# A change to a kernel

A Trainium2 kernel in raw Bass. Each change is traced through the code before it is run; then its result is given, and at the end why.

## The inputs

The reference program's inputs, by name, type and shape:

~~~text
L0_attn_x: float32 [8, 1024, 512]
L0_attn_Wd_q_w: float32 [512, 256]
L0_attn_Wd_q_b: float32 [256]
L0_attn_Wu_q_w: float32 [256, 512]
L0_attn_Wu_q_b: float32 [512]
L0_attn_Wq_r_w: float32 [256, 512]
L0_attn_Wq_r_b: float32 [512]
L0_attn_Wk_r_w: float32 [512, 512]
L0_attn_Wk_r_b: float32 [512]
L0_attn_Wd_kv_w: float32 [512, 256]
L0_attn_Wd_kv_b: float32 [256]
L0_attn_Wu_k_w: float32 [256, 512]
L0_attn_Wu_k_b: float32 [512]
L0_attn_Wu_v_w: float32 [256, 512]
L0_attn_Wu_v_b: float32 [512]
L0_attn_Wo_w: float32 [512, 512]
L0_attn_Wo_b: float32 [512]
L0_ffn_W_r: float32 [512, 512]
L0_ffn_W_k: float32 [512, 512]
L0_ffn_W_v: float32 [512, 512]
L0_ffn_mu_r: float32 [512]
L0_ffn_mu_k: float32 [512]
~~~

## The kernel

This version passes the check below. Parts that the changes do not touch are left out, as marked.

~~~python
import itertools
from contextlib import ExitStack
import concourse.bass as bass
from concourse import mybir
F32 = mybir.dt.float32
F32R = mybir.dt.float32r
ALU = mybir.AluOpType
ACT = mybir.ActivationFunctionType
AX = mybir.AxisListType.X
B, S, D, H = 8, 1024, 512, 16
DL = 256
HD = D // H
P = 128
FC = D // P
LC = DL // P
HG = P // HD
NG = B * FC
CH = 512
TPC = CH // P
CPB = S // CH
# ... lines 21 to 25 left out
def is_first(c):
    return type(c) is int and c == 0
def fold_block(nc, sem, t, w, att, drams, x_v, x_in, x_loaded, ln):
    (wdq_d, wdkv_d, wuq_d, wqr_d, wuk_d, wuv_d, wkr_d, bdq_d, bdkv_d, buq_d, bqr_d, buk_d, bkr_d, buv_d,
     cos_d, sin_d, ident_d) = drams
    with ExitStack() as ctx:
        def sb(name, shape, dt=F32):
            return ctx.enter_context(nc.sbuf_tensor(name, shape, dt))
# ... lines 34 to 69 left out
        stats, mv, rstd, minus_half = (ln[k] for k in ("stats", "mv", "rstd", "minus_half"))
        ln_step, rstd_done, normed, transposed, xhi_done, xlo_done, half_set = (
# ... lines 72 to 240 left out
NQ = S // CH
QT = CH // P
ROWS = 3 * HD
MR = 4
# ... lines 245 to 249 left out
USE = (tiles(0, 0, HALF_TILES) + tiles(1, 0, UNIT_TILES) + [(0, HALF_TILES, 0)]
       + tiles(1, UNIT_TILES, HALF_TILES) + [(1, HALF_TILES, 0)])
USES = len(USE)
STEPS = USES
ROWS_AT = [USE.index((half, HALF_TILES, 0)) for half in range(2)]
BANK = [(sum(j < HALF_TILES for _, j, _ in USE[:u]) + (USE[u][1] == HALF_TILES)) % MR for u in range(USES)]
# ... lines 256 to 261 left out
def slot_buffers(sb, r, margin=0):
# ... lines 263 to 277 left out
            "bo": sb("bo", [P, D]), "gate3": sb("gate3", [P, D])}
# ... lines 279 to 283 left out
def raw_weights2(sb):
    return [sb("early_inverse", [P, B - 1, SC]), sb("raw_skip2", [P, FC * D - (B - 1) * SC])] + [sb(f"raw_{k}", [P, FC, D]) for k in "kr"]
def mix_start(buffers, small, raw, inverse, own, sem):
    return {
        **{k: buffers[k][:] for k in ("o_hi", "o_lo", "x_in", "bo", "gate3", "relu")},
        "o_in": own("o_in", [P, FC, CH]),
        "w_hi": {k: buffers[f"w_{k}_hi"][:] for k in "ok"},
        "w_lo": {k: buffers[f"w_{k}_lo"][:] for k in "okr"},
        "w_raw": {k: a[:] for k, a in zip("okr", raw)},
        "sums": buffers["relu"][:].rearrange("p r t -> p (r t)")[:, 0:(B - 1) * SC].rearrange("p (b c) -> p b c", b=B - 1),
        "inverse": inverse[:],
        **small,
        "w_loaded": {k: sem(f"w_loaded_{k}") for k in "okrv"},
        "small_loaded": sem("small_loaded"),
        "x_loaded": sem("mix_x_loaded"), "o_loaded": sem("o_loaded"), "inv_loaded": sem("inv_loaded"),
        "o_div": sem("o_div"), "oh_done": sem("oh_done"), "ol_done": sem("ol_done"),
        "w_split_hi": sem("w_split_hi"), "w_split_lo": sem("w_split_lo"),
        "l_loaded": sem("l_loaded"), "inv_done": sem("inv_done"), "inv_stored": sem("inv_stored"),
        "o_stored": [sem(f"o_stored{q}") for q in range(NQ)],
        "l_stored": [sem(f"l_stored{q}") for q in range(NQ)],
    }
def by_batch(a):
    return a.rearrange("(b h) t -> b (h t)", b=B).rearrange("b (p c) -> p b c", p=P)
def load_inverse(sp, mix, inv_d, dst, b, par):
    cs = slice(par * CH, (par + 1) * CH)
    inv_v = inv_d.rearrange("(b g a) t -> b g a t", g=FC, a=HG)
    for a in range(HG):
        sp.dma_start(dst[a * HD:(a + 1) * HD, :, :].bitcast(F32),
                     inv_v[b, :, a, cs].rearrange("(o g) t -> o g t", o=1).broadcast_to([HD, FC, CH])
                     ).then_inc(mix["inv_loaded"], 16)
def load_heads(sp, mix, o_d, b, par):
    o_v = o_d.rearrange("(b g) p t -> b p g t", g=FC)
    sp.dma_start(mix["o_in"][:], o_v[b, :, :, par * CH:(par + 1) * CH]).then_inc(mix["o_loaded"], 16)
def load_group(sp, att, scratch, n, r):
    qh_d, ql_d, kh_d, kl_d, v_d = scratch
    for part, src in enumerate((qh_d, ql_d, qh_d)):
        for qc in range(NQ):
            sp.dma_start(att["q"][r][part * HD:(part + 1) * HD, qc, :, :].bitcast(F32),
                         src[n, :, qc * CH:(qc + 1) * CH].rearrange("(a p) t -> p a t", p=HD)).then_inc(att["loaded"][r], 16)
    for part, src in enumerate((kh_d, kh_d, kl_d)):
        sp.dma_start(att["k"][r][part * HD:(part + 1) * HD, :, :].bitcast(F32),
                     src[n].rearrange("(a p) t -> p a t", p=HD)).then_inc(att["loaded"][r], 16)
    sp.dma_start(att["v"][r][:], v_d[n]).then_inc(att["v_loaded"][r], 16)
def max_product(nc, pe, att, banks, ident, m, r, loads, u):
    half, j, kc = USE[u]
    bank = banks[BANK[u]]
    if EARLIER[u] >= 0 or not is_first(m):
        pe.wait_ge(att["m_read"], m * USES + EARLIER[u] + 1)
    if j == HALF_TILES:
        pe.wait_ge(att["m_rows"], m * 2 + half + 1)
        nc.tensor.transpose(bank[0:HALF_TILES, 0:P], att["row_max"][:, half, :], ident[:]).then_inc(att["m_scored"], 1)
        return
    if u == 0:
        pe.wait_ge(att["loaded"][r], 16 * LOADS * loads)
# ... lines 338 to 340 left out
def max_reduce(nc, dve, att, banks, m, u):
    half, j, kc = USE[u]
    bank = banks[BANK[u]]
    part_max, row_max, neg_max = att["part_max"], att["row_max"], att["neg_max"]
    dve.wait_ge(att["m_scored"], m * USES + u + 1)
# ... lines 346 to 360 left out
def project_block(nc, sem, held, t, w, x_v, x_in, x_loaded, ln, att, grouped, scratch):
# ... lines 362 to 366 left out
    RING = 4
# ... lines 368 to 371 left out
    with ExitStack() as ctx:
        def sb(name, shape, dt=F32):
            return ctx.enter_context(nc.sbuf_tensor(name, shape, dt))
# ... lines 375 to 377 left out
        stats, mv, rstd, minus_half = (ln[k] for k in ("stats", "mv", "rstd", "minus_half"))
# ... lines 379 to 387 left out
        rotated_too = ctx.enter_context(nc.psum_tensor("ps_rotated", [P, 2, CH], F32))
        ps_t = [turned[:, i, :] for i in range(TR)]
        ps_r = rotated_too[:, 0, :]
        ps_m = [two[:, i, :] for two in (turned, rotated_too) for i in range(2)]
        ps_p = [ctx.enter_context(nc.psum_tensor(f"ps_p{i}", [P, CH], F32)) for i in range(RING)]
        ln_step, rstd_done, normed, transposed, xhi_done, xlo_done = (
# ... lines 394 to 590 left out
        def _(dve):
            def statistics(c, par, loads):
                dve.wait_ge(x_loaded[par], 16 * loads)
                x = x_in[par]
                for s in range(TPC):
                    v = nc.vector.bn_stats(stats[:, s, :], x[:, s, :])
                v.then_inc(ln_step, 1)
                dve.wait_ge(ln_step, c * 3 + 1)
                dve.sem_inc(held, 1)
                for s in range(TPC):
                    v = nc.vector.bn_aggr(mv[:, s, :], stats[:, s, :])
                v.then_inc(ln_step, 1)
                dve.wait_ge(ln_step, c * 3 + 2)
                nc.vector.tensor_scalar(rstd[:, :], mv[:, :, 1], EPS, None, ALU.add).then_inc(ln_step, 1)
# ... lines 605 to 687 left out
def attend_block(nc, sem, held, t, att, scratch, o_d, l_s, inv_d, slot2, mix, x_v, wo_d, wr_d, wk_d, bo_d, mur_d, muk_d):
    KB = 2
    ROUNDS = KT // KB
    UNITS = NQ * ROUNDS
    UT = KB * HG
    TILES = UNITS * UT
    SR = 3
    PR = 3
# ... lines 696 to 698 left out
    RUN = TILES + NQ
    L_AT = 2 * UT
    HALF_RUN = ROUNDS * UT + 1
    assert RUN % SR == 0 and R3 * UNITS % PR == 0
    def is_last(n):
        return type(n) is int and n == NG - 1
    def place(e):
        return e + (e >= L_AT) + (e >= L_AT + ROUNDS * UT)
    def l_place(n, qc):
        return RUN if is_last(n) and qc == NQ - 1 else L_AT + (qc + 1) * HALF_RUN
    def taken(n, v):
# ... lines 710 to 715 stand in the diff
        l_d = l_s.rearrange("(n a) t -> n a t", a=HG)
        ctx.enter_context(nc.sbuf_tensor("slot1_place", [P, SLOT], F32, side="right"))
        group_views(att, slot2)
        qs, ks, vt, ones = att["q"], att["k"], att["v"], att["ones"]
        loaded, v_loaded, m_scored, m_read, m_stacked = (att[k] for k in ("loaded", "v_loaded", "m_scored", "m_read", "m_stacked"))
        probs = sb("probs", [P, PR, KB, HG, CH])
        pairs = sb("pairs", [P, ROUNDS, HG, CH])
        o_sb = sb("o_sb", [P, NQ, CH])
        l_sb = sb("l_sb", [P, NQ, CH])
# ... lines 725 to 730 stand in the diff
        pv_done = sem("pv_done")
        pair_done = sem("pair_done")
# ... lines 733 to 738 left out
        def rounds(step):
            for n in range(NG):
                step(n // R3, n % R3, n)
        @block.sync
        def _(sp):
            def store_o(n, qc):
                sp.wait_ge(o_out, n * NQ + qc + 1)
                sp.sem_inc(held, 1)
                sp.dma_start(o_d[n, :, qc * CH:(qc + 1) * CH], o_sb[:, qc, :]).then_inc(o_stored[qc], 16)
            def store_l(n, qc):
                sp.wait_ge(exped, taken(n, l_place(n, qc)))
                sp.sem_inc(held, 1)
                sp.dma_start(l_d[n, :, qc * CH:(qc + 1) * CH], l_sb[0:P - HD + 1:HD, qc, :]).then_inc(l_stored[qc], 16)
            def load_weight(k, src):
                sp.dma_start(mix["w_raw"][k], src.rearrange("(c p) n -> p c n", p=P)).then_inc(mix["w_loaded"][k], 16)
# ... lines 754 to 761 left out
            def first_chunk_of_the_mix():
                load_weight("o", wo_d)
# ... lines 764 to 777 stand in the diff
                    load_group(sp, att, scratch, n + 2, (r + 2) % R3)
                elif n + 2 == NG:
                    weights_of_the_mix()
                else:
                    first_chunk_of_the_mix()
# ... lines 783 to 795 stand in the diff
            for r in range(1, R3):
                sp.dma_start(ks[r][ROWS:ROWS + 1, :, :].bitcast(F32),
                             ks[0][ROWS:ROWS + 1, :, :].bitcast(F32)).then_inc(rows_set, 16)
            rounds(step)
            store_o(NG - 1, 1)
            store_l(NG - 1, 1)
        SPREAD = [[1] * UT + [0] for _ in range(UNITS)]
        SPREAD[ROUNDS][UT] = 1
        SPREAD[UNITS - 1][UT] = 1
# ... lines 805 to 810 stand in the diff
                v = place(u * UT + x)
                if u == 0 and x == 0 and type(n) is int and n == 1:
# ... lines 813 to 821 stand in the diff
                if u == 0:
                    pe.wait_ge(v_loaded[r], 16 * (i + 1))
                if w == 0 and not (is_first(n) and qc == 0):
                    pe.wait_ge(o_out, n * NQ + qc)
                pe.wait_ge(exped, taken(n, place(u * UT + UT - 1)))
                for k in range(KB):
                    kt = w * KB + k
                    for a in range(HG):
                        m = nc.tensor.matmul(ps_o[a * HD:(a + 1) * HD, :], vt[r][:, kt, a * HD:(a + 1) * HD],
                                             probs[:, (r * UNITS + u) % PR, k, a, :], start=kt == 0, stop=kt == KT - 1)
# ... lines 832 to 838 stand in the diff
                    elif k == 0:
                        pe.wait_ge(joined, 16 * (n * NQ + qc + 1))
# ... lines 841 to 852 stand in the diff
                        nc.tensor.matmul(l[a * HD:(a + 1) * HD, :], ones[:, :], pairs[:, w, a, :], start=w == 0, stop=False)
                pv(n, i, r, UNITS - 1)
                for k in range(KB):
                    for a in range(HG):
                        m = nc.tensor.matmul(l[a * HD:(a + 1) * HD, :], ones[:, :], probs[:, (r * UNITS + UNITS - 1) % PR, k, a, :],
# ... lines 858 to 884 left out
        def _(act):
            def take_o(n, qc):
                act.wait_ge(pv_done, n * UNITS + (qc + 1) * ROUNDS)
                if not is_first(n):
                    act.wait_ge(o_stored[qc], 16 * n)
                nc.scalar.copy(o_sb[:, qc, :], ps_o[:, :]).then_inc(o_out, 1)
            def take_l(n, qc):
                v = l_place(n, qc)
# ... lines 893 to 899 stand in the diff
                        take_o(n, 0)
                    if u == ROUNDS + 2:
                        take_l(n, 0)
                    if u == 1 and not is_first(n):
                        take_o(n - 1, 1)
                    if u == 2 and not is_first(n):
                        take_l(n - 1, 1)
                    if u >= PR or not is_first(n):
                        act.wait_ge(pv_done, n * UNITS + u - PR + 1)
                        qc, w = divmod(u - PR, ROUNDS)
# ... lines 910 to 916 stand in the diff
                    take_l(n, 1)
            rounds(step)
        @block.gpsimd
        def _(pool):
            def step(i, r, n):
                if is_last(n):
                    return
                for u in range(UNITS):
                    qc, w = divmod(u, ROUNDS)
                    h = n * NQ + qc
# ... lines 927 to 935 left out
                    pool.wait_ge(exped, taken(n, place(u * UT + UT - 1)))
                    nc.gpsimd.tensor_tensor(pairs[:, w, :, :], probs[:, (r * UNITS + u) % PR, 0, :, :], probs[:, (r * UNITS + u) % PR, 1, :, :],
                                            ALU.add).then_inc(pair_done, 1)
                    if w == 1:
                        pool.wait_ge(pair_done, h * ADDS + 2)
                        nc.gpsimd.dma_start(pairs[:, 1, :, :], pairs[:, 0, :, :], accum_op=ALU.add).then_inc(joined, 16)
                    if w == 3:
                        pool.wait_ge(pair_done, h * ADDS + 4)
                        nc.gpsimd.tensor_tensor(pairs[:, 3, :, :], pairs[:, 2, :, :], pairs[:, 3, :, :],
                                                ALU.add).then_inc(pair_done, 1)
            rounds(step)
        @block.vector
        def _(dve):
            def step(i, r, n):
                def weight_high(k):
                    dve.wait_ge(mix["w_loaded"][k], 16)
                    nc.vector.tensor_copy(mix["w_hi"][k], mix["w_raw"][k]).then_inc(mix["w_split_hi"], 1)
                def weight_low(k, split):
                    dve.wait_ge(mix["w_split_hi"], split)
                    nc.vector.tensor_tensor(mix["w_lo"][k], mix["w_raw"][k], mix["w_hi"][k], ALU.subtract).then_inc(mix["w_split_lo"], 1)
                def pair(u):
                    qc, w = divmod(u, ROUNDS)
                    h = n * NQ + qc
                    if w == 0 and qc == 0:
                        dve.wait_ge(joined, 16 * h)
                        dve.wait_ge(pair_done, h * ADDS)
                    elif w == 0:
                        dve.wait_ge(joined_last, 1)
                    elif w == 1:
                        dve.wait_ge(sum_done, (h - 1) * SUMS + 1)
                    elif w == 3:
                        dve.wait_ge(sum_done, h * SUMS)
                    dve.wait_ge(exped, taken(n, place(u * UT + UT - 1)))
                    nc.vector.tensor_tensor(pairs[:, w, :, :], probs[:, (r * UNITS + u) % PR, 0, :, :], probs[:, (r * UNITS + u) % PR, 1, :, :],
                                            ALU.add).then_inc(pair_done, 1)
                def pair_onto(w, h, done):
                    dve.wait_ge(pair_done, h * ADDS + w + 1)
                    nc.vector.tensor_tensor(pairs[:, w, :, :], pairs[:, w - 1, :, :], pairs[:, w, :, :], ALU.add).then_inc(done, 1)
# ... lines 974 to 979 left out
                pair(0)
                pair(1)
                pair_onto(1, n * NQ, joined_last)
                pair(2)
                dve.wait_ge(mix["inv_stored"], 16)
                weight_high("o")
                pair(3)
# ... lines 987 to 1001 stand in the diff
def mix_block(nc, sem, held, t, mix, x_v, o_d, l_d, inv_d, wv_d, out_d):
    RELU = 2
    with ExitStack() as ctx:
        def sb(name, shape, dt=F32):
            return ctx.enter_context(nc.sbuf_tensor(name, shape, dt))
        w_hi = {**mix["w_hi"], **{k: sb(f"mix_w_{k}_hi", [P, FC, D], F32R)[:] for k in "rv"}}
        w_lo = {**mix["w_lo"], "v": sb("mix_w_v_lo", [P, FC, D], F32R)[:]}
        bo, mu_r, mu_k, x_in = mix["bo"], mix["mu_r"], mix["mu_k"], mix["x_in"]
        o_in, o_hi, o_lo = mix["o_in"], mix["o_hi"], mix["o_lo"]
        xk_hi = sb("xk_hi", [P, FC, CH], F32R)
        xk_lo = sb("xk_lo", [P, FC, CH], F32R)
        xr_hi = sb("xr_hi", [P, FC, CH], F32R)
        xr_lo = sb("xr_lo", [P, FC, CH], F32R)
        ka_hi = sb("ka_hi", [P, FC, CH], F32R)
        ka_lo = sb("ka_lo", [P, FC, CH], F32R)
        xs = [sb(f"xs{i}", [P, TPC, D]) for i in range(2)]
# ... lines 1018 to 1024 stand in the diff
        xT = [sb(f"xT{i}", [P, FC, CH + 1]) for i in range(2)]
        stats, mv, rstd, minus_half = (mix[k] for k in ("stats", "mv", "rstd", "minus_half"))
        ps_t = [ctx.enter_context(nc.psum_tensor(f"mix_t{i}", [P, CH], F32)) for i in range(FC)]
        ps_p = [ctx.enter_context(nc.psum_tensor(f"mix_p{i}", [P, CH], F32)) for i in range(TPC)]
        w_loaded, small_loaded, w_split_hi, w_split_lo = (mix[k] for k in ("w_loaded", "small_loaded", "w_split_hi", "w_split_lo"))
        l_loaded, inv_done, inv_stored = (mix[k] for k in ("l_loaded", "inv_done", "inv_stored"))
        x_loaded, o_loaded, inv_loaded = (mix[k] for k in ("x_loaded", "o_loaded", "inv_loaded"))
        o_div, oh_done, ol_done = (mix[k] for k in ("o_div", "oh_done", "ol_done"))
        xb_done = sem("xb_done")
        wo_done = sem("wo_done")
        x1_done = sem("x1_done")
        ln_step = sem("mix_ln_step")
# ... lines 1037 to 1052 left out
        xrh_done = sem("xrh_done")
        xrl_done = sem("xrl_done")
# ... lines 1055 to 1062 left out
        gated = sem("gated")
        out_done = sem("out_done")
# ... lines 1065 to 1073 stand in the diff
            with eng.Fori(1, last_i) as i:
                body(i, False)
# ... lines 1076 to 1089 stand in the diff
            def body(i, last):
                for par in range(CPB):
                    c = i * CPB + par
                    if not last:
                        sp.wait_ge(wo_done, c * TPC + 2 * TPC)
                        sp.sem_inc(held, 1)
# ... lines 1096 to 1101 stand in the diff
                        for s in range(TPC):
                            sp.wait_ge(out_done, c * TPC + s + 1)
# ... lines 1104 to 1112 left out
        def _(pe):
# ... lines 1114 to 1123 left out
            def project(c):
                pe.wait_ge(ol_done, c + 1)
                for s in range(TPC):
                    if type(c) is not int or c >= 2:
                        pe.wait_ge(gated, (c - 2) * TPC + s + 1)
                    by_token(s, o_hi, o_lo, "o").then_inc(wo_done, 1)
# ... lines 1130 to 1137 left out
            def body(i, last):
                for par in range(CPB):
                    c = i * CPB + par
                    more = not (last and par == CPB - 1)
                    if more:
# ... lines 1143 to 1149 stand in the diff
                        else:
                            pe.wait_ge(gated, (c - 1) * TPC + g + 1)
                        gs = slice(g * P, (g + 1) * P)
# ... lines 1153 to 1166 stand in the diff
            pe.wait_ge(w_split_lo, 1)
            project(0)
# ... lines 1169 to 1171 left out
        def _(act):
            def weights_high(k):
                act.wait_ge(w_loaded[k], 16)
                nc.scalar.copy(w_hi[k], w_raw[k]).then_inc(w_split_hi, 1)
            def o_high(c):
                act.wait_ge(o_div, c + 1)
                if not is_first(c):
                    act.wait_ge(wo_done, c * TPC)
                nc.scalar.copy(o_hi[:], o_in[:]).then_inc(oh_done, 1)
            def x_T(c, par, batch):
                for f in range(FC):
# ... lines 1183 to 1189 left out
                    nc.scalar.copy(xT[par][:, f, 1:CH + 1], ps_t[f][:, :]).then_inc(xT_done, 1)
# ... lines 1191 to 1200 left out
            def highs(c):
# ... lines 1202 to 1208 left out
                nc.scalar.copy(xr_hi[:], diff[:]).then_inc(xrh_done, 1)
            def body(i, last):
                for par in range(CPB):
                    c = i * CPB + par
                    more = not (last and par == CPB - 1)
                    def square_hi(g):
# ... lines 1215 to 1217 left out
                        nc.scalar.copy(ka_hi[:, g, :], relu[:, g % RELU, :]).then_inc(kah_done, 1)
                    for g in range(FC):
# ... lines 1220 to 1222 left out
                        nc.scalar.activation(relu[:, g % RELU, :], ps_p[g][:, :], ACT.Relu).then_inc(relu_done, 1)
# ... lines 1224 to 1226 left out
                    for s in range(TPC):
                        act.wait_ge(r_done, c * TPC + s + 1)
                        if s == 0 and not is_first(c):
                            act.wait_ge(out_stored, 32 * c)
                        nc.scalar.activation(gate[s], ps_p[s][:, :], ACT.Sigmoid).then_inc(gate_done, 1)
                    if more:
                        x_T(c + 1, 1 - par, i + par)
                        if not (last and par == CPB - 2):
                            o_high(c + 2)
                        if last and par == CPB - 2:
# ... lines 1237 to 1247 stand in the diff
        def _(pool):
            nc.gpsimd.memset(xT[0][:, :, 0:1], 0.0).then_inc(zero_done, 1)
# ... lines 1250 to 1252 left out
            def inv_std(c):
                pool.wait_ge(ln_step, c * 3 + 3)
                nc.gpsimd.tensor_tensor(rstd[:, :], rstd[:, :], minus_half[:, :], ALU.pow).then_inc(rstd_done, 1)
            def divide(c):
                pool.wait_ge(o_loaded, 16 * (c + 1))
                pool.wait_ge(inv_loaded, 16 * HG * (c + 1))
                nc.gpsimd.tensor_tensor(o_in[:], o_in[:], o_lo[:].bitcast(F32), ALU.mult).then_inc(o_div, 1)
            def o_low(c):
                pool.wait_ge(oh_done, c + 1)
                nc.gpsimd.tensor_tensor(o_lo[:], o_in[:], o_hi[:], ALU.subtract).then_inc(ol_done, 1)
# ... lines 1263 to 1269 stand in the diff
                    pool.wait_ge(xr_done, c)
                pool.sem_inc(held, 1)
                nc.gpsimd.tensor_copy(xT[1][:, :, 0:1], xT[0][:, :, CH:CH + 1]).then_inc(edge_done, 1)
            def body(i, last):
                for par in range(CPB):
# ... lines 1275 to 1278 left out
                    for g in range(FC):
                        pool.wait_ge(relu_done, c * FC + g + 1)
                        nc.gpsimd.tensor_tensor(relu[:, g % RELU, :], relu[:, g % RELU, :], relu[:, g % RELU, :],
                                                ALU.mult).then_inc(sq_done, 1)
# ... lines 1283 to 1292 left out
                    for s in range(TPC):
                        pool.wait_ge(gated, c * TPC + s + 1)
                        nc.gpsimd.tensor_tensor(gate[s], gate[s], xs[par][:, s, :], ALU.add).then_inc(out_done, 1)
# ... lines 1296 to 1307 stand in the diff
            def weights_low(n):
# ... lines 1309 to 1326 stand in the diff
                    v = nc.vector.bn_aggr(mv[:, s, :], stats[:, s, :])
                v.then_inc(ln_step, 1)
                dve.wait_ge(ln_step, c * 3 + 2)
                nc.vector.tensor_scalar(rstd[:, :], mv[:, :, 1], EPS, None, ALU.add).then_inc(ln_step, 1)
            def normalise(c, par):
                x = xs[par]
                dve.wait_ge(rstd_done, c + 1)
                if not is_first(c):
                    dve.wait_ge(transposed, c * FC)
                for s in range(TPC):
                    v = nc.vector.tensor_scalar(xn[:, s, :], x[:, s, :], mv[:, s, 0:1], rstd[:, s:s + 1],
# ... lines 1338 to 1346 stand in the diff
                if par == 0:
                    dve.wait_ge(zero_done, 1)
# ... lines 1349 to 1351 left out
                nc.vector.tensor_tensor(diff[:], cur, prev, ALU.subtract).then_inc(diff_done, 1)
                dve.wait_ge(diff_done, c + 1)
                for f in range(FC):
                    v = nc.vector.scalar_tensor_tensor(mixed[:, f, :], diff[:, f, :], mu_k[:, f:f + 1], prev[:, f, :],
# ... lines 1356 to 1359 left out
                for f in range(FC):
                    if f in (0, 2):
                        free_bank(1 + f // 2)
                    v = nc.vector.scalar_tensor_tensor(diff[:, f, :], diff[:, f, :], mu_r[:, f:f + 1], prev[:, f, :],
                                                       ALU.mult, ALU.add)
                v.then_inc(xr_done, 1)
                free_bank(3)
            def quarter_shift(c, par, seen, free_bank=lambda s: None):
                mix_k, x, before = xT[1 - par][:, :, 1:CH + 1], xT[par][:, :, 1:CH + 1], xT[par][:, :, 0:CH]
                def low(f):
                    dve.wait_ge(*((xkh_done, c + 1) if f == FC - 1 else (quarter_hi, seen + f + 1)))
                    nc.vector.tensor_tensor(xk_lo[:, f, :], mix_k[:, f, :], xk_hi[:, f, :],
# ... lines 1372 to 1378 stand in the diff
                for f in range(FC):
                    dve.wait_ge(xT_done, c * FC + f + 1)
                    nc.vector.tensor_tensor(diff[:, f, :], x[:, f, :], before[:, f, :],
                                            ALU.subtract).then_inc(diff_done if f == FC - 1 else quarter_diff, 1)
                    dve.wait_ge(*((diff_done, c + 1) if f == FC - 1 else (quarter_diff, seen + f + 1)))
                    nc.vector.scalar_tensor_tensor(mix_k[:, f, :], diff[:, f, :], mu_k[:, f:f + 1], before[:, f, :],
                                                   ALU.mult, ALU.add).then_inc(xk_done if f == FC - 1 else quarter_mixed, 1)
                    if f >= 1:
                        low(f - 1)
                        free_bank(f - 1)
                low(FC - 1)
                for f in range(FC):
                    v = nc.vector.scalar_tensor_tensor(diff[:, f, :], diff[:, f, :], mu_r[:, f:f + 1], before[:, f, :],
                                                       ALU.mult, ALU.add)
                v.then_inc(xr_done, 1)
                free_bank(FC - 1)
# ... lines 1395 to 1415 stand in the diff
                        dve.wait_ge(v_done, c * TPC + s + 1)
# ... lines 1417 to 1445 stand in the diff
    def scratch(name, shape, dt):
        return nc.dram_tensor(name, shape, dt, kind="Internal").ap()
    qk = [scratch(n, (B, FC, P, S), F32) for n in ("q_hi_scratch", "q_lo_scratch", "k_hi_scratch", "k_lo_scratch")]
    v_s = scratch("v_scratch", (B, FC, P, KT, P), F32)
    o_s = scratch("o_scratch", (NG, P, S), F32)
    l_s = scratch("l_scratch", (NG * HG, S), F32)
    inv_s = scratch("inv_scratch", (NG * HG, S), F32)
    x_v = x.rearrange("b (h s p) d -> b h p s d", h=CPB, p=P)
    with ExitStack() as ctx:
        def sem(name):
            return ctx.enter_context(nc.semaphore(name))
        held = sem("held")
        def lasting(name, shape, dt=F32):
            return ctx.enter_context(nc.sbuf_tensor(name, shape, dt))
# ... lines 1460 to 1474 left out
            "loaded": [sem(f"stack_loaded{r}") for r in range(R3)],
# ... lines 1476 to 1478 left out
            "m_read": sem("m_read"),
# ... lines 1480 to 1485 left out
        with ExitStack() as early:
            def sb(name, shape, dt=F32):
                return early.enter_context(nc.sbuf_tensor(name, shape, dt))
# ... lines 1489 to 1496 left out
            x_in = [early.enter_context(nc.sbuf_tensor(f"x_in{i}", [P, TPC, D], F32, side="right")) for i in range(CPB)]
            early.enter_context(nc.sbuf_tensor("slot1_rest", [P, SLOT - CPB * TPC * D], F32, side="right"))
            x_loaded = [sem(f"x_loaded{i}") for i in range(CPB)]
            ln = {
                "xT_hi": [sb("xT_hi0", [P, FC, CH], F32R)], "xT_lo": [sb("xT_lo0", [P, FC, CH], F32R)],
                "stats": sb("ln_stats", [P, TPC, 6]), "mv": sb("ln_mv", [P, TPC, 2]),
                "rstd": sb("ln_rstd", [P, TPC]), "minus_half": sb("ln_minus_half", [P, TPC]),
                "turned": early.enter_context(nc.psum_tensor("ps_turned", [P, TR, CH], F32)),
                **{k: sem(k) for k in ("ln_step", "rstd_done", "normed", "transposed", "xhi_done", "xlo_done", "half_set")},
# ... lines 1506 to 1511 left out
        mix = mix_start({**mix0, **mix_buffers2(lasting)}, small, raw0[2:] + raw2[2:], raw2[0], lasting, sem)
# ... lines 1513 to 1515 left out
def kernel(**inputs):
# ... lines 1517 to 1519 left out
    def given(name):
# ... lines 1521 to 1552 left out
~~~

## The check

Each version is built for the chip and then run in the instruction-level simulator with its race detector on. The run must end, and the outputs must be finite and agree with the reference within bounds. A version can fail by a data race, a semaphore race, a deadlock, NaN or inf, wrong values, a read of memory that it has not written, or a refusal by the build. The simulator fills memory that was never written with NaN and refuses most reads of bytes that still belong to an earlier tile.

## Change 1, to the kernel above

~~~diff
--- before.py
+++ after.py
@@ -710,6 +710,10 @@
         if is_first(n):
             return v + (v < L_AT)
         return n * RUN + v
+    def in_last(n, v):
+        if is_last(n):
+            return v
+        return v - RUN if n == NG - 2 and v >= RUN else None
     with ExitStack() as ctx:
         def sb(name, shape, dt=F32):
             return ctx.enter_context(nc.sbuf_tensor(name, shape, dt))
@@ -725,6 +729,11 @@
         ps_s = [ctx.enter_context(nc.psum_tensor(f"ps_s{i}", [P, CH], F32)) for i in range(SR)]
         ps_m = [ctx.enter_context(nc.psum_tensor(f"ps_m{i}", [P, CH], F32)) for i in range(MR)]
         ps_o = ctx.enter_context(nc.psum_tensor("ps_o", [P, CH], F32))
+        wide = ps_s + ps_m
+        WR = SR + MR
+        def bank(n, v):
+            w = in_last(n, v)
+            return ps_s[v % SR] if w is None else wide[w % WR]
         rows_set = sem("rows_set")
         scored = sem("scored")
         exped = sem("exped")
@@ -764,14 +773,17 @@
                 for q in range(NQ):
                     sp.wait_ge(o_stored[q], 16 * FC)
                 load_heads(sp, mix, o_d, 0, 0)
+                sp.wait_ge(mix["inv_stored"], 16)
+                load_inverse(sp, mix, inv_d, mix["o_lo"], 0, 0)
+                load_inverse(sp, mix, inv_d, mix["w_hi"]["k"], 0, 1)
                 sp.dma_start(mix["bo"], bo_d.rearrange("(a n) -> a n", a=1).broadcast_to([P, D])).then_inc(mix["small_loaded"], 16)
                 sp.dma_start(mix["x_in"], x_v[0, 0]).then_inc(mix["x_loaded"], 16)
             def first_inverse_of_the_mix():
                 sp.wait_ge(mix["inv_done"], 1)
                 sp.dma_start(by_batch(inv_d)[:, 0:B - 1, :], mix["inverse"]).then_inc(mix["inv_stored"], 16)
-                sp.wait_ge(mix["inv_stored"], 16)
-                load_inverse(sp, mix, inv_d, mix["o_lo"], 0, 0)
             def step(i, r, n):
+                if is_last(n):
+                    first_inverse_of_the_mix()
                 if not is_first(n):
                     sp.wait_ge(pv_done, n * UNITS)
                 if n + 2 < NG:
@@ -783,13 +795,14 @@
                 if not is_first(n):
                     store_o(n - 1, 1)
                     store_l(n - 1, 1)
-                if is_last(n):
-                    first_inverse_of_the_mix()
-                else:
+                if not is_last(n):
                     stack_max(sp, held, att, n + 1, (r + 1) % R3, 0)
                 store_o(n, 0)
                 store_l(n, 0)
-                if not is_last(n):
+                if is_last(n):
+                    sp.wait_ge(mix["ol_done"], 1)
+                    load_heads(sp, mix, o_d, 0, 1)
+                else:
                     stack_max(sp, held, att, n + 1, (r + 1) % R3, 1)
             for s in att["v_stored"]:
                 sp.wait_ge(s, 16 * B * CPB)
@@ -805,6 +818,17 @@
         assert sum(map(sum, SPREAD)) == STEPS
         @block.tensor
         def _(pe):
+            def bank_free(n, v):
+                w = in_last(n, v)
+                if w is None:
+                    if v >= SR or not is_first(n):
+                        pe.wait_ge(exped, taken(n, v - SR))
+                elif w < SR:
+                    pe.wait_ge(exped, taken(NG - 1, w - SR))
+                elif w < WR:
+                    pe.wait_ge(m_read, NG * USES)
+                else:
+                    pe.wait_ge(exped, taken(NG - 1, w - WR))
             def scores(n, r, u, x):
                 qc, w = divmod(u, ROUNDS)
                 a, kt = x % HG, w * KB + x // HG
@@ -813,9 +837,8 @@
                     pe.wait_ge(rows_set, 16 * (R3 - 1))
                 if w == 0 and x == 0:
                     pe.wait_ge(m_stacked[qc], 16 * (n + 1))
-                if v >= SR or not is_first(n):
-                    pe.wait_ge(exped, taken(n, v - SR))
-                nc.tensor.matmul(ps_s[v % SR][:, :], ks[r][:, a, kt * P:(kt + 1) * P],
+                bank_free(n, v)
+                nc.tensor.matmul(bank(n, v)[:, :], ks[r][:, a, kt * P:(kt + 1) * P],
                                  qs[r][:, qc, a, :], start=True, stop=True).then_inc(scored, 1)
             def pv(n, i, r, u):
                 qc, w = divmod(u, ROUNDS)
@@ -832,7 +855,7 @@
                 m.then_inc(pv_done, 1)
             def sums(n, qc):
                 v = l_place(n, qc)
-                pe.wait_ge(exped, taken(n, v - SR))
+                bank_free(n, v)
                 for k, w in enumerate(SUMMED):
                     if k == 0 and is_last(n):
                         pe.wait_ge(joined_last, 1)
@@ -841,12 +864,12 @@
                     else:
                         pe.wait_ge(pair_done, (n * NQ + qc + 1) * ADDS)
                     for a in range(HG):
-                        m = nc.tensor.matmul(ps_s[v % SR][a * HD:(a + 1) * HD, :], ones[:, :], pairs[:, w, a, :],
+                        m = nc.tensor.matmul(bank(n, v)[a * HD:(a + 1) * HD, :], ones[:, :], pairs[:, w, a, :],
                                              start=k == 0, stop=k == SUMS - 1)
                     m.then_inc(sum_done, 1)
             def pv_and_sums_at_the_end(n, i, r):
-                l = ps_s[l_place(n, 1) % SR]
-                pe.wait_ge(exped, taken(n, l_place(n, 1) - SR))
+                l = bank(n, l_place(n, 1))
+                bank_free(n, l_place(n, 1))
                 for w in range(ROUNDS - 1):
                     pe.wait_ge(pair_done, (n * NQ + 1) * ADDS + w + 1)
                     for a in range(HG):
@@ -893,7 +916,7 @@
                 act.wait_ge(sum_done, (n * NQ + qc + 1) * SUMS)
                 if not is_first(n):
                     act.wait_ge(l_stored[qc], 16 * n)
-                nc.scalar.copy(l_sb[:, qc, :], ps_s[v % SR][:, :]).then_inc(exped, 1)
+                nc.scalar.copy(l_sb[:, qc, :], bank(n, v)[:, :]).then_inc(exped, 1)
             def step(i, r, n):
                 for u in range(UNITS):
                     if u == ROUNDS + 1:
@@ -910,7 +933,7 @@
                         act.wait_ge(pair_done, (n * NQ + qc) * ADDS + w + 1)
                     for x in range(UT):
                         act.wait_ge(scored, n * TILES + u * UT + x + 1)
-                        nc.scalar.activation(probs[:, (r * UNITS + u) % PR, x // HG, x % HG, :], ps_s[place(u * UT + x) % SR][:, :],
+                        nc.scalar.activation(probs[:, (r * UNITS + u) % PR, x // HG, x % HG, :], bank(n, place(u * UT + x))[:, :],
                                              ACT.Exp, scale=SCALE).then_inc(exped, 1)
                 if is_last(n):
                     take_o(n, 1)
@@ -987,15 +1010,13 @@
                 pair_onto(3, n * NQ, pair_done)
                 weight_low("o", 1)
                 pair(4)
-                weight_high("k")
+                pair(5)
                 dve.wait_ge(mix["o_loaded"], 16)
                 dve.wait_ge(mix["inv_loaded"], 16 * HG)
                 nc.vector.tensor_tensor(mix["o_in"][:], mix["o_in"][:], mix["o_lo"].bitcast(F32), ALU.mult).then_inc(mix["o_div"], 1)
-                pair(5)
-                weight_low("k", 2)
+                pair(6)
                 dve.wait_ge(mix["o_div"], 1)
                 nc.vector.tensor_copy(mix["o_hi"], mix["o_in"][:]).then_inc(mix["oh_done"], 1)
-                pair(6)
                 dve.wait_ge(mix["oh_done"], 1)
                 nc.vector.tensor_tensor(mix["o_lo"], mix["o_in"][:], mix["o_hi"], ALU.subtract).then_inc(mix["ol_done"], 1)
             rounds(step)
@@ -1018,7 +1039,7 @@
         diff = sb("diff", [P, FC, CH])
         mixed = sb("mixed", [P, FC, CH])
         relu = mix["relu"]
-        w_raw = {**mix["w_raw"], "v": diff[:]}
+        w_raw = {**mix["w_raw"], "v": x_in[:]}
         xn = mixed
         gate_most = sb("gate", [P, TPC - 1, D])
         gate = [gate_most[:, s, :] for s in range(TPC - 1)] + [mix["gate3"]]
@@ -1065,9 +1086,9 @@
         out_stored = sem("out_stored")
         block = ctx.enter_context(nc.Block())
         out_v = out_d.rearrange("b (h s p) d -> b h p s d", h=CPB, p=P)
-        ORDER = "okrv"
+        ORDER = "orkv"
         sums, inv = (gate[s][:, 0:SC].rearrange("p (b c) -> p b c", b=1) for s in range(2))
-        first_inverse = ka_hi
+        first_inverse = w_hi["k"]
         last_i = B - 1
         def chunks(eng, body):
             body(0, False)
@@ -1076,14 +1097,12 @@
             body(last_i, True)
         @block.sync
         def _(sp):
-            load_heads(sp, mix, o_d, 0, 1)
-            load_inverse(sp, mix, inv_d, first_inverse, 0, 1)
-            sp.dma_start(diff[:], wv_d.rearrange("(c p) n -> p c n", p=P)).then_inc(w_loaded["v"], 16)
+            sp.dma_start(xs[1][:], x_v[0, 1]).then_inc(x_loaded, 16)
+            sp.wait_ge(xb_done, TPC)
+            sp.dma_start(x_in[:], wv_d.rearrange("(c p) n -> p c n", p=P)).then_inc(w_loaded["v"], 16)
             for stored in mix["l_stored"] + mix["o_stored"]:
                 sp.wait_ge(stored, 16 * NG)
             sp.dma_start(sums, by_batch(l_d)[:, B - 1:B, :]).then_inc(l_loaded, 16)
-            sp.wait_ge(xb_done, TPC)
-            sp.dma_start(x_in[:], x_v[0, 1]).then_inc(x_loaded, 16)
             sp.wait_ge(inv_done, 2)
             sp.dma_start(by_batch(inv_d)[:, B - 1:B, :], inv).then_inc(inv_stored, 16)
             sp.wait_ge(inv_stored, 32)
@@ -1096,6 +1115,8 @@
                         load_heads(sp, mix, o_d, i + 1, par)
                         load_inverse(sp, mix, inv_d, o_lo, i + 1, par)
                         sp.wait_ge(xb_done, c * TPC + 2 * TPC)
+                        if is_first(c):
+                            sp.wait_ge(w_split_lo, len(ORDER))
                         sp.sem_inc(held, 1)
                         sp.dma_start(x_in[:], x_v[i + 1, par]).then_inc(x_loaded, 16)
                     if last and par == CPB - 1:
@@ -1143,7 +1164,7 @@
                         project(c + 1)
                     pe.wait_ge(xkl_done, c + 1)
                     if is_first(c):
-                        pe.wait_ge(w_split_lo, 2)
+                        pe.wait_ge(w_split_lo, 3)
                     for g in range(FC):
                         if more:
                             pe.wait_ge(x1_done, (c + 1) * TPC + g + 1)
@@ -1153,14 +1174,14 @@
                         product(ps_p[g][:, :], lambda f: w_hi["k"][:, f, gs], lambda f: w_lo["k"][:, f, gs],
                                 lambda f: xk_hi[:, f, :], lambda f: xk_lo[:, f, :]).then_inc(k_done, 1)
                     pe.wait_ge(xrl_done, c + 1)
-                    if is_first(c):
-                        pe.wait_ge(w_split_lo, len(ORDER))
                     for s in range(TPC):
                         pe.wait_ge(relu_done, c * TPC + s + 1)
                         by_token(s, xr_hi, xr_lo, "r").then_inc(r_done, 1)
                     if more:
                         transposes(c + 1)
                     pe.wait_ge(kal_done, c * FC + FC)
+                    if is_first(c):
+                        pe.wait_ge(w_split_lo, len(ORDER))
                     for s in range(TPC):
                         pe.wait_ge(gate_done, c * TPC + s + 1)
                         by_token(s, ka_hi, ka_lo, "v").then_inc(v_done, 1)
@@ -1237,11 +1258,13 @@
                             quarter_highs(c + 1, 1 - par, FC - 1)
                         else:
                             highs(c + 1)
-            for k in ORDER[2:]:
-                weights_high(k)
+            weights_high("r")
+            act.wait_ge(o_div, 2)
+            weights_high("k")
             o_high(1)
             x_T(0, 0, 0)
             quarter_highs(0, 0, 0)
+            weights_high("v")
             act.wait_ge(inv_stored, 32)
             chunks(act, body)
         @block.gpsimd
@@ -1263,7 +1286,8 @@
             def add_bias(c, par, s):
                 if s == 0:
                     pool.wait_ge(x_loaded, 16 * (c + 1))
-                nc.gpsimd.tensor_tensor(xs[par][:, s, :], x_in[:, s, :], bo[:, :], ALU.add).then_inc(xb_done, 1)
+                given = xs[par] if type(c) is int and c == 1 else x_in
+                nc.gpsimd.tensor_tensor(xs[par][:, s, :], given[:, s, :], bo[:, :], ALU.add).then_inc(xb_done, 1)
             def edge(c):
                 pool.wait_ge(xT_done, c * FC + FC)
                 if not is_first(c):
@@ -1296,12 +1320,11 @@
                         if two_more:
                             pool.wait_ge(out_done, c * TPC + s + 1)
                             add_bias(c + 2, par, s)
-            for s in range(TPC):
-                add_bias(0, 0, s)
+            for c in range(CPB):
+                for s in range(TPC):
+                    add_bias(c, c, s)
             inv_std(0)
             edge(0)
-            for s in range(TPC):
-                add_bias(1, 1, s)
             chunks(pool, body)
         @block.vector
         def _(dve):
@@ -1309,18 +1332,17 @@
                 k = ORDER[n]
                 dve.wait_ge(w_split_hi, n + 1)
                 nc.vector.tensor_tensor(w_lo[k], w_raw[k], w_hi[k], ALU.subtract).then_inc(w_split_lo, 1)
-            def residual(c, par):
+            def residual(c, par, s):
                 x = xs[par]
-                for s in range(TPC):
-                    dve.wait_ge(xb_done, c * TPC + s + 1)
-                    dve.wait_ge(wo_done, c * TPC + s + 1)
-                    nc.vector.tensor_tensor(x[:, s, :], ps_p[s][:, :], x[:, s, :], ALU.add).then_inc(x1_done, 1)
-            def statistics(c, par):
-                x = xs[par]
-                for s in range(TPC):
-                    dve.wait_ge(x1_done, c * TPC + s + 1)
-                    v = nc.vector.bn_stats(stats[:, s, :], x[:, s, :])
-                v.then_inc(ln_step, 1)
+                dve.wait_ge(xb_done, c * TPC + s + 1)
+                dve.wait_ge(wo_done, c * TPC + s + 1)
+                nc.vector.tensor_tensor(x[:, s, :], ps_p[s][:, :], x[:, s, :], ALU.add).then_inc(x1_done, 1)
+            def row_stats(c, par, s):
+                dve.wait_ge(x1_done, c * TPC + s + 1)
+                v = nc.vector.bn_stats(stats[:, s, :], xs[par][:, s, :])
+                if s == TPC - 1:
+                    v.then_inc(ln_step, 1)
+            def statistics(c):
                 dve.wait_ge(ln_step, c * 3 + 1)
                 dve.sem_inc(held, 1)
                 for s in range(TPC):
@@ -1338,9 +1360,15 @@
                                                 ALU.subtract, ALU.mult)
                 v.then_inc(normed, 1)
             def norm(c, par):
-                if not (type(c) is int and c == 1):
-                    residual(c, par)
-                statistics(c, par)
+                for s in range(TPC):
+                    if not (type(c) is int and c == 1):
+                        residual(c, par, s)
+                        if s >= 2:
+                            row_stats(c, par, s - 2)
+                shift_low_r(c - 1)
+                for s in range(0 if type(c) is int and c == 1 else TPC - 2, TPC):
+                    row_stats(c, par, s)
+                statistics(c)
                 normalise(c, par)
             def shift(c, par, batch, free_bank=lambda s: None):
                 dve.wait_ge(xT_done, c * FC + FC)
@@ -1372,7 +1400,6 @@
                                             ALU.subtract).then_inc(xkl_done if f == FC - 1 else quarter_lo, 1)
                 if is_first(c):
                     dve.wait_ge(zero_done, 1)
-                    dve.wait_ge(w_split_lo, len(ORDER))
                 else:
                     dve.wait_ge(edge_done, B)
                     dve.wait_ge(xrl_done, c)
@@ -1395,21 +1422,23 @@
             def shift_low_r(c):
                 dve.wait_ge(xrh_done, c + 1)
                 nc.vector.tensor_tensor(xr_lo[:], diff[:], xr_hi[:], ALU.subtract).then_inc(xrl_done, 1)
-            def shift_low(c):
+            def shift_low_k(c):
                 dve.wait_ge(xkh_done, c + 1)
                 nc.vector.tensor_tensor(xk_lo[:], mixed[:], xk_hi[:], ALU.subtract).then_inc(xkl_done, 1)
-                dve.wait_ge(xrh_done, c + 1)
-                nc.vector.tensor_tensor(xr_lo[:], diff[:], xr_hi[:], ALU.subtract).then_inc(xrl_done, 1)
             def body(i, last):
                 for par in range(CPB):
                     c = i * CPB + par
                     more = not (last and par == CPB - 1)
                     def square_lo(g):
                         dve.wait_ge(kah_done, c * FC + g + 1)
+                        if g == 0 and is_first(c):
+                            dve.wait_ge(w_split_lo, len(ORDER))
                         nc.vector.tensor_tensor(ka_lo[:, g, :], relu[:, g % RELU, :], ka_hi[:, g, :],
                                                 ALU.subtract).then_inc(kal_done, 1)
                     if more:
                         norm(c + 1, 1 - par)
+                    else:
+                        shift_low_r(c)
                     for g in range(FC):
                         square_lo(g)
                     def gated_value(s):
@@ -1417,29 +1446,34 @@
                         nc.vector.tensor_tensor(gate[s], ps_p[s][:, :], gate[s], ALU.mult).then_inc(gated, 1)
                     if last and par == CPB - 2:
                         quarter_shift(c + 1, 1 - par, FC - 1, gated_value)
-                        shift_low_r(c + 1)
                     elif more:
                         shift(c + 1, 1 - par, i if par == 0 else i + 1, gated_value)
-                        shift_low(c + 1)
+                        shift_low_k(c + 1)
                     else:
                         for s in range(TPC):
                             gated_value(s)
-            weights_low(2)
-            residual(0, 0)
-            statistics(0, 0)
+            weights_low(1)
             dve.wait_ge(o_loaded, 32)
             dve.wait_ge(inv_loaded, 32 * HG)
-            nc.vector.tensor_tensor(o_in[:], o_in[:], first_inverse[:].bitcast(F32), ALU.mult).then_inc(o_div, 1)
+            nc.vector.tensor_tensor(o_in[:], o_in[:], first_inverse.bitcast(F32), ALU.mult).then_inc(o_div, 1)
+            residual(0, 0, 0)
+            residual(0, 0, 1)
+            row_stats(0, 0, 0)
+            weights_low(2)
+            residual(0, 0, 2)
+            row_stats(0, 0, 1)
+            row_stats(0, 0, 2)
+            residual(0, 0, 3)
+            row_stats(0, 0, 3)
+            statistics(0)
             normalise(0, 0)
             dve.wait_ge(oh_done, 2)
             nc.vector.tensor_tensor(o_lo[:], o_in[:], o_hi[:], ALU.subtract).then_inc(ol_done, 1)
-            weights_low(3)
             dve.wait_ge(small_loaded, 16 * 3)
-            quarter_shift(0, 0, 0)
-            residual(1, 1)
+            quarter_shift(0, 0, 0, lambda s: residual(1, 1, s))
             dve.wait_ge(l_loaded, 32)
             nc.vector.reciprocal(inv, sums).then_inc(inv_done, 1)
-            shift_low_r(0)
+            weights_low(3)
             chunks(dve, body)
 def block_program(nc, x, wdqT, bdq, wuq, buq, wqr, bqr, wkr, bkr, wdkvT, bdkv, wuk, buk, wuv, buv, wo, bo,
                   wrT, wkT, wvT, mu_r, mu_k, cos, sin, ident, out):
~~~

### Trace

1. The hunks, in order.
- `in_last`: maps the positions of group 31, and group 30's late sum, to an index w.
- `wide`, `WR`, `bank`: 3 `ps_s` and 4 `ps_m` banks form a ring of 7 for that run.
- `first_chunk_of_the_mix`: waits for `inv_stored` 16, then loads two inverses, into `o_lo` and `w_hi["k"]`, both on `inv_loaded`.
- SP `step`: `first_inverse_of_the_mix` moves to the start of the last step; `load_heads(0, 1)` moves into attend behind `ol_done` 1.
- PE and ACT: `bank_free` and `bank(n, v)` replace `ps_s[v % SR]` and its waits.
- DVE, last step: the split of k is removed, and `pair(5)` and `pair(6)` move earlier.
- Mix: raw v moves from `diff` to `x_in`; `ORDER` is "orkv"; `first_inverse` is `w_hi["k"]`.
- Mix SP: chunk 1 of x goes straight into `xs[1]`; wv goes into `x_in`; the reload of `x_in` waits for `w_split_lo` 4.
- PE waits for split counts 3 and 4. ACT splits r, k, v. Pool `add_bias` reads `xs[1]` for c=1. DVE residual, row statistics and the low parts are reordered.

2. Positions. KT=8, so ROUNDS=4, UNITS=8, UT=8, TILES=64, RUN=66. Places are 0..15, 17..48 and 50..65. Sums stand at 49 and 66; group 30's second sum is at v=82. `in_last(30, 82)` gives 16, and 16 % 7 = 2, so it uses `ps_s[2]`. The previous holder is w=9, and `bank_free` waits for `taken(31, 9)`. Sum 49 takes bank 0 after w=42. Sum 66 takes bank 3 after w=59. ACT's `take_l` calls the same `bank(n, v)` with the same v. The mapping agrees on both sides.

3. Entry to the ring. For w=0..2 the wait is `taken(31, w - 3)`, which is positions 63..65 of run 30, in `ps_s[0..2]`. This is right. For w=3..6 the wait is `m_read >= NG * USES`: every max bank has been read. Could PE wait here for products that it has not issued yet? `SPREAD` sums to STEPS=66 within a group's 8 units, so group 31's products belong to step 30. The step loop itself is in the left-out lines 858 to 884. `take_o(n - 1, 1)` at u==1 fits scores of a group issued in its own step. Nothing printed shows a cycle. The PSUM sharing with VectorE ends at `m_read`.

4. The moved inverse store. `first_inverse_of_the_mix` waits for `inv_done` 1 at the start of step 31. `first_chunk_of_the_mix` is now printed whole and holds no load of `sums`, so that load is not behind this wait in the same function. Its site is in left-out lines, with `weights_of_the_mix` called at n=30. The place where DVE computes the reciprocal is left out too. No cycle is visible.

5. DVE in the last step. `pair(5)`, then the wait for `o_loaded` 16 and `inv_loaded` 64, the multiply, `pair(6)`, then the high and low parts of o. SP waits for `ol_done` 1 before `load_heads(0, 1)` overwrites `o_in`, so the DVE reads are finished. `store_o(30, 1)` is issued before that wait, so ACT's `o_stored[1]` wait of 16 * 31 can be met. No deadlock here.

6. The counts on `inv_loaded`. Each `load_inverse` issues HG=4 DMAs of 16, so 64 in all. SP now issues:
`load_inverse(sp, mix, inv_d, mix["o_lo"], 0, 0)`
`load_inverse(sp, mix, inv_d, mix["w_hi"]["k"], 0, 1)`
with nothing between them. Eight DMAs are in flight on one semaphore, which ends at 128. DVE's first reader is `dve.wait_ge(mix["inv_loaded"], 16 * HG)`, a wait for 64, followed at once by the multiply that reads `mix["o_lo"]`. Which increments can make 64? The first four DMAs in full, or for instance 63 from them and 1 from the fifth. Does the common SP queue exclude the second case? The Trainium skill's DMA page says completion is not FIFO per issuing engine, and that two DMAs in flight sharing one semaphore let a threshold pass before the earlier one has fully landed. It asks for one semaphore per in-flight slot. Queue order therefore does not close this question.

7. Does some other wait bound the second load? Before the change it was issued in the mix block, and DVE had already passed its wait for 64 in attend. Now `sp.wait_ge(mix["inv_stored"], 16)` stands before both loads, and `ol_done` comes after both. The wait for 64 can be met by increments of different DMAs on any schedule where both loads are issued, and the multiply can read parts of `o_lo` that have not landed. The later wait in mix, `32 * HG` = 128, is the full total and is sound.

8. `x_loaded` by the same method. Chunk 0 of x is loaded in attend for 16. Mix SP starts with `sp.dma_start(xs[1][:], x_v[0, 1]).then_inc(x_loaded, 16)`, while `sp.wait_ge(xb_done, TPC)` now stands after it. Pool's `add_bias(0, 0, 0)` waits for `x_loaded` 16. No printed wait on `x_loaded` stands between the two DMAs. This may be a second instance of the same kind.

9. The weights. `w_split_hi` counts o=1, r=2, k=3, v=4. `weights_low(1)`, `(2)` and `(3)` wait for 2, 3 and 4. PE waits for 3 before the k product and for 4 before v. ACT waits for `o_div` 2 before it overwrites `w_hi["k"]`, after DVE has read the second inverse there. `x_in` receives wv after `xb_done` 4, and its reload waits for `w_split_lo` 4. These close.

10. The remaining DVE order. `norm(c + 1)` calls `shift_low_r(c)` before `shift` rewrites `diff`; the last chunk calls it in the `else`. Residual 1 in the `quarter_shift` callback reads `ps_p[s]` after `wo_done` 4+s+1. `project(1)` waits for `ol_done` 2, which DVE raises after all four residuals of chunk 0. PE has `project(c + 1)` before its wait for `xkl_done`. No cycle is found.

11. Weighing. The new bank ring holds as far as printed. The `inv_loaded` wait for 64, with 128 in flight, is a fault on every schedule, comes first in program order and concerns semaphore counts before values. The `x_loaded` overlap comes later and is less certain. The expected report is a wait that different increments can meet. The doubt left is whether the checker credits order to DMAs of one queue.

Verdict before the run: it fails with a semaphore race (chance of passing: 17 in 100).

### Result

The version failed with a semaphore race.

~~~text
SemaphoreRace: DVE (I-25841) waits for semaphore $163 inv_loaded >= 64, which can be met by SP (I-4064) (incremented it to 16), SP (I-4065) (incremented it to 32), SP (I-4066) (incremented it to 48), SP (I-4067) (incremented it to 64) and also by SP (I-4068) (incremented it to 80), SP (I-4069) (incremented it to 96), SP (I-4070) (incremented it to 112), SP (I-4071) (incremented it to 128): on hardware the wait may pass after either.
~~~

## Trying a fix

Steps 6 and 7 found it: SP's I-4064 to I-4067 are the `o_lo` load, I-4068 to I-4071 the `w_hi["k"]` load, and DVE's I-25841 waits for 64. The second load needs a wait between. Step 8's `x_loaded` overlap is removed by issuing chunk 1 after `xb_done`.

~~~diff
--- before.py
+++ after.py
@@ -776,4 +776,5 @@
                 sp.wait_ge(mix["inv_stored"], 16)
                 load_inverse(sp, mix, inv_d, mix["o_lo"], 0, 0)
+                sp.wait_ge(mix["inv_loaded"], 16 * HG)
                 load_inverse(sp, mix, inv_d, mix["w_hi"]["k"], 0, 1)
                 sp.dma_start(mix["bo"], bo_d.rearrange("(a n) -> a n", a=1).broadcast_to([P, D])).then_inc(mix["small_loaded"], 16)
@@ -1098,5 +1099,4 @@
         @block.sync
         def _(sp):
-            sp.dma_start(xs[1][:], x_v[0, 1]).then_inc(x_loaded, 16)
             sp.wait_ge(xb_done, TPC)
             sp.dma_start(x_in[:], wv_d.rearrange("(c p) n -> p c n", p=P)).then_inc(w_loaded["v"], 16)
@@ -1104,4 +1104,5 @@
                 sp.wait_ge(stored, 16 * NG)
             sp.dma_start(sums, by_batch(l_d)[:, B - 1:B, :]).then_inc(l_loaded, 16)
+            sp.dma_start(xs[1][:], x_v[0, 1]).then_inc(x_loaded, 16)
             sp.wait_ge(inv_done, 2)
             sp.dma_start(by_batch(inv_d)[:, B - 1:B, :], inv).then_inc(inv_stored, 16)
~~~

Increments 65 to 128 now follow the 64 that DVE counts. Chunk 1 of x follows Pool's first `x_loaded` wait, through `xb_done`, and all waits on `o_stored` and `l_stored`, so it cannot overwrite `o_sb` or `l_sb` under a store if the spaces coincide. Neither wait depends on work behind it: the first needs only issued DMAs, and Pool raises `xb_done` before it asks for chunk 1. A fault in left-out lines or buffer overlap remains the main risk. Chance of passing: 77 in 100.

The patched version passed the check.

The pass confirms that the wait between the two loads closes the reported race, and this is a cure. Moving chunk 1 of x was tested only together with it, so step 8's overlap is not proven a fault; that `xs[1]` may share space with `o_sb` or `l_sb` was a guess at layout. The patched version was not run on a chip. It gives up the overlap of the two inverse loads and the early issue of chunk 1, which now also follows the waits on the stores. If only the counts mattered there, a wait for `x_loaded` 16 before that DMA would do.

## Why change 1 failed

A wait for at least a count tolerates increments that it did not count where they are ordered after the wait or after the increments that it counted. By the Trainium skill's DMA page completion is not FIFO per issuing engine, so SP's queue gives neither order. Before the change mix issued the second load with no printed wait in front of it in mix. That version passed, and its load came after DVE's wait in attend. A chip could be harmed: by that page the wait may pass with part of `o_lo` not landed. No chip run was made, so wrong output there was not observed.

The trace in hindsight. The forecast before the run was right. Step 6 decided it, and step 7 held in finding no other wait between the two batches. Steps 3 and 4 leave the absence of a cycle partly to left-out lines; the patched version completed the check with that bank ring and that inverse store as they were. Step 8 left the `x_loaded` overlap open. The patched version removes it by issuing chunk 1 after `xb_done`, so its pass settles neither the check's view of that overlap nor a chip's.

To carry over. When a DMA batch is moved up beside another on the same semaphore, check every wait for a partial total that both batches can now meet; order the second batch behind the first one's full count or behind each such wait, or, if the batches are split over two semaphores, recount later cumulative waits such as the one in `divide`.
